# A change to a kernel

A Trainium2 kernel in raw Bass. Each change is traced through the code before it is run; then its result is given, and at the end why.

## The inputs

The reference program's inputs, by name, type and shape:

~~~text
L0_attn_x: float32 [4, 512, 512]
L0_attn_Wq: float32 [512, 2048]
L0_attn_Wk: float32 [512, 2048]
L0_attn_Wv: float32 [512, 2048]
L0_attn_Wa: float32 [512, 2048]
L0_attn_ba: float32 [2048]
L0_attn_Wb: float32 [512, 16]
L0_attn_bb: float32 [16]
L0_attn_Wg: float32 [512, 2048]
L0_attn_Wo: float32 [2048, 512]
L0_attn_cqw: float32 [2048, 1, 4]
L0_attn_cqb: float32 [2048]
L0_attn_ckw: float32 [2048, 1, 4]
L0_attn_ckb: float32 [2048]
L0_attn_cvw: float32 [2048, 1, 4]
L0_attn_cvb: float32 [2048]
L0_attn_ln_w: float32 [128]
L0_attn_ln_b: float32 [128]
L0_ffn_W_up: float32 [2048, 512]
L0_ffn_W_gate: float32 [2048, 512]
L0_ffn_W_down: float32 [512, 2048]
~~~

## The kernel

This version passes the check below. Parts that the changes do not touch are left out, as marked.

~~~python
import numpy as np
import concourse.bass as bass
from concourse import mybir
from contextlib import ExitStack
F32 = mybir.dt.float32
F32R = mybir.dt.float32r
ALU = mybir.AluOpType
ACT = mybir.ActivationFunctionType
AX = mybir.AxisListType
P = 128
B, S, HID = 4, 512, 512
NH, DV, KW = 16, 128, 4
E = 2048
HB = NH * B
CH = 32
NCH = S // CH
BL = 8
NBL = CH // BL
PAIRS = BL * (BL - 1) // 2
# ... lines 20 to 34 left out
    def sem(self, name):
        return self.ctx.enter_context(self.nc.semaphore(f"{self.phase}_{name}"))
# ... lines 37 to 41 left out
def projections(nc, x, w_mats, ba, wb, bb, conv_w, conv_b, scr):
    with ExitStack() as ctx:
# ... lines 44 to 55 left out
        outs = {n: m.sb(f"o_{n}", [P, NCH, B, CH]) for n in ("q", "k", "ng", "vt", "A", "g")}
# ... lines 57 to 65 left out
        s_x = [m.sem(f"x{i}") for i in range(4)]
# ... lines 67 to 78 left out
        s_y = m.sem("y")
# ... lines 80 to 86 left out
        s_ng = m.sem("ng")
# ... lines 88 to 90 left out
        s_st = {n: m.sem(f"st_{n}") for n in ("q", "k", "ng", "vt", "A", "g", "r")}
# ... lines 92 to 104 left out
        def _(sp):
            for i in range(NT):
                if i >= 4:
                    sp.wait_ge(s_xt, i - 3)
                sp.dma_start(x_in[:, i % 4, :, :], x_rows[i, :, :].rearrange("p (k d) -> p k d", k=KT)).then_inc(s_x[i % 4], 16)
# ... lines 110 to 130 left out
            def head(h, first, left):
                if not first:
                    sp.wait_ge(s_st["ng"], 16 * h)
                sp.dma_start(outs["ng"][:, :, :, :].rearrange("p c b t -> p (c b t)"),
# ... lines 135 to 138 left out
                store("ng")
# ... lines 140 to 163 left out
        def _(pool):
# ... lines 165 to 175 left out
            def head(h, first):
                n = [0]
                def step(ins):
# ... lines 179 to 181 left out
                def mul(out, in0, in1, after=None):
                    if after:
                        pool.wait_ge(s_pr, N_PR * h + after)
                    return step(nc.gpsimd.tensor_tensor(out, in0, in1, ALU.mult))
# ... lines 186 to 191 left out
                step(nc.gpsimd.memset(to(tI, mid), 1.0))
                step(nc.gpsimd.tensor_copy(to(tI, mid - 1), at(av, mid - 1)))
# ... lines 194 to 196 left out
                step(nc.gpsimd.tensor_copy(to(tI, 5), at(ra, 4)))
# ... lines 198 to 200 left out
                step(nc.gpsimd.tensor_copy(to(tA, 2), at(ra, 3)))
                k = mul(to(tA, 0), to(tA, 1), at(ra, 1), k)
                step(nc.gpsimd.tensor_copy(to(tA, 4), at(av, 4)))
# ... lines 204 to 213 left out
                step(nc.gpsimd.tensor_copy(rv[:, 1, :, :, 0:1], rv[:, 0, :, :, 0:1]))
# ... lines 215 to 219 left out
        def _(act):
# ... lines 221 to 236 left out
            def head(h, first, more):
# ... lines 238 to 242 left out
                def rows(mat):
# ... lines 244 to 247 left out
                    for b in range(B):
                        act.wait_ge(s_mm, TILES * h + PER_MAT * mat + b + 1)
                        nc.scalar.activation(y[YB[mat]][:, b, KW - 1:], bank[PER_MAT * mat + b][:, :], ACT.Copy).then_inc(s_y, 1)
# ... lines 251 to 286 left out
        def _(pe):
            pe.wait_ge(s_id, 2)
            for i in range(NT):
                pe.wait_ge(s_x[i % 4], 16 * (i // 4 + 1))
# ... lines 291 to 296 left out
            def product(out, mat, b):
                passes = [(w_hi, x_hi), (w_hi, x_lo), (w_lo, x_hi)]
                for k in range(KT):
                    for n, (w, xx) in enumerate(passes):
                        last = nc.tensor.matmul(out, w[:, mat, k, :], xx[:, k, b * S:(b + 1) * S],
# ... lines 302 to 307 left out
            def head(h, first):
                for mat in range(5):
                    pe.wait_ge(s_wlo, 5 * h + mat + 2)
                    for b in range(B):
                        j = PER_MAT * mat + b
                        before = j - 5
                        if before < 0 and j == 0:
                            if not first:
                                pe.wait_ge(s_y, 12 * h)
# ... lines 317 to 320 left out
                        else:
                            pe.wait_ge(s_y, 12 * h + before - PER_MAT + 1)
# ... lines 323 to 327 left out
        def _(dve):
# ... lines 329 to 344 left out
            def scaled_v(h):
                dve.wait_ge(s_silu, 3 * h + 1)
                dve.wait_ge(s_pr, N_PR * (h + 1))
                for b in range(B):
                    out = outs["vt"][:, :, b, :]
                    last = nc.vector.scalar_tensor_tensor(out=out, in0=tile(cv[CV[V]], b), scalar=float(DV) ** 0.5, in1=out,
                                                          op0=ALU.mult, op1=ALU.mult)
                last.then_inc(s_vt, 1)
            def head(h, first, more):
# ... lines 354 to 357 left out
                def taps_of(mat):
                    n = CV[mat]
                    dve.wait_ge(s_y, 12 * h + 4 * n + 4)
# ... lines 361 to 368 left out
                    nc.vector.tensor_scalar(out, yy[:, :, KW - 1:], tap(KW - 1), bias, ALU.mult, ALU.add).then_inc(s_tap, 1)
                    for k in range(KW - 1):
                        dve.wait_ge(s_tap, 12 * h + KW * n + k + 1)
                        nc.vector.scalar_tensor_tensor(out=out, in0=yy[:, :, k:k + S], scalar=tap(k), in1=out,
                                                       op0=ALU.mult, op1=ALU.add).then_inc(s_tap, 1)
                    split(mat)
                for b in range(B):
                    dve.wait_ge(s_mm, TILES * h + PER_MAT * A + b + 1)
                    nc.vector.tensor_scalar(av[:, b, :], bank[PER_MAT * A + b][:, :], ba_sb[:, bass.ds(h, 1)], Z_MIN,
                                            ALU.add, ALU.max).then_inc(s_z, 1)
                dve.wait_ge(s_exp, h + 1)
                nc.vector.tensor_scalar(ra[:, :, :], ra[:, :, :], 1.0, None, ALU.add).then_inc(s_ra, 1)
                dve.wait_ge(s_ra, h + 1)
                dve.wait_ge(s_bb, 16 * h + 16)
                for b in range(B):
                    out = outs["ng"][:, :, b, :]
                    last = nc.vector.scalar_tensor_tensor(out=out, in0=tile(ra, b), scalar=-1.0 / DV, in1=out,
                                                          op0=ALU.mult, op1=ALU.mult)
                last.then_inc(s_ng, 1)
                split(A)
                taps_of(V)
                taps_of(Q)
                scaled_v(h)
                taps_of(K)
                split(G)
            head(0, True, True)
            with dve.Fori(1, NH - 1) as h:
                head(h, False, True)
            head(NH - 1, False, False)
def recurrence(nc, scr):
    GR = HB // 4
    off = [sum(BL - 1 - i for i in range(j)) for j in range(BL)]
    HALF, QUART = HB // 2, HB // 4
    with ExitStack() as ctx:
        m = Mem(nc, ctx, "pb")
        kq = [m.sb(f"kq{i}", [P, 2, HB, CH]) for i in range(2)]
        ng = m.sb("ng", [P, HB, CH])
        rr = [m.sb(f"rr{i}", [P, 2, HB, NBL]) for i in range(2)]
        vt = m.sb("vt", [P, HB, CH])
        W = m.sb("W", [P, HB, CH])
        O = [m.sb(f"O{i}", [P, HB, CH]) for i in range(2)]
        X = m.sb("X", [P, HB, CH])
        XT = m.sb("XT", [P, GR, P])
        KTr = m.sb("KT", [P, GR, P])
        Gm = m.sb("Gm", [P, GR, 2, 4, CH])
        mask = m.sb("mask", [P, 2, 4, CH])
        crow = m.sb("crow", [P, HALF, P])
        UT = m.sb("UT", [P, HB, P])
        gst = m.sb("gst", [CH, 2, 512])
        gb = [m.sb(f"gb{i}", [P, HB, PAIRS]) for i in range(NBL)]
        tmp = m.sb("tmp", [P, HB, BL - 1])
        ident = m.sb("ident", [P, P])
        warm = m.sb("warm", [P, 512], mybir.dt.bfloat16)
        ps = [m.ps(f"ps{i}") for i in range(8)]
        psT, psD, wx = ps[0:2], ps[2:6], ps[6:8]
        w_of = [t[:, 0:HALF * BL].rearrange("p (h t) -> p h t", t=BL) for t in wx]
        x_of = [t[:, HALF * BL:2 * HALF * BL].rearrange("p (h t) -> p h t", t=BL) for t in wx]
        s_id = m.sem("id")
        s_mask = m.sem("mask")
        s_kq = [m.sem(f"kq{i}") for i in range(2)]
        s_ngl = m.sem("ngl")
        s_rl = [m.sem(f"rl{i}") for i in range(2)]
        s_vl = m.sem("vl")
        s_crl = m.sem("crl")
        s_cr = m.sem("cr")
        s_cw = m.sem("cw")
        s_xc = m.sem("xc")
        s_gw = [m.sem(f"gw{i}") for i in range(2)]
        s_gc = m.sem("gc")
        s_gb = [m.sem(f"gb{i}") for i in range(NBL)]
        s_tp = m.sem("tp")
        s_te = m.sem("te")
        s_dp = m.sem("dp")
        s_de = m.sem("de")
# ... lines 443 to 448 stand in the diff
        s_tk = m.sem("tk")
        s_wn = m.sem("wn")
        s_rs = m.sem("rs")
        s_us = m.sem("us")
        s_os = [m.sem(f"os{i}") for i in range(2)]
        T_START, T_CH = 12, 32
        T_GRAM = [4, 9, 12, 13]
        T_KT = [20, 21, 26, 27]
        T_XT, T_XT_LAST = [0, 5, 10, 14, 18, 22, 28, 30], [0, 4, 8, 10, 12, 14, 16, 18]
        t_xt = lambda n, hf, more: (T_XT if more else T_XT_LAST)[2 * n + hf]
        t_later = lambda hf, more: 2 + (5 if more else 4) * hf
        t_first = lambda hf: 16 + 8 * hf
        D_START, D_CH = 10, 32
        d_cross = lambda n, hf, more: 26 + hf if n == NBL - 1 and more else 2 * n + hf
# ... lines 463 to 475 stand in the diff
                sp.dma_start(flat(dst), flat(scr[name][c, :, :, :])).then_inc(sem, 16)
            def load_kq(c, p):
                load(kq[p][:, 0, :, :], "k", c, s_kq[p])
                load(kq[p][:, 1, :, :], "q", c, s_kq[p])
                for i in range(2):
                    sp.dma_start(flat(rr[p][:, i, :, :]), scr["r"][i, c, :, :, :, :].rearrange("p h b n -> p (h b n)")).then_inc(s_rl[p], 16)
            def load_crow(c, hf):
                sp.dma_start(flat(crow[:, :, :]), scr["crow"][c, HALF * hf:HALF * (hf + 1), :].rearrange("h v -> (h v)").partition_broadcast(P)).then_inc(s_crl, 16)
            def write_gram(c, at, j):
                sp.wait_ge(s_te, at + 1 + 4)
                sp.dma_start(scr["gram"][c, 0:CH * HB * CH].rearrange("(j x) -> j x", j=CH)[:, 512 * j:512 * j + 512],
                             gst[:, j % 2, :]).then_inc(s_gw[j % 2], 16)
            def compact(c):
                for k in range(2):
                    sp.wait_ge(s_gw[k], 32 * (c + 1))
                row = HB * CH
                with nc.allow_non_contiguous_dma(reason="compaction to the pairs, once per chunk"):
                    for j in range(BL - 1):
                        first = j * row + j + 1
                        src = scr["gram"][c, first:first + NBL * (BL * row + BL)].rearrange("(n s) -> n s", n=NBL)[:, 0:row]
                        sp.dma_start(scr["pairs"][c, :, :, off[j]:off[j + 1]],
                                     src.rearrange("n (h t) -> n h t", t=CH)[:, :, 0:BL - 1 - j]).then_inc(s_gc, 16)
            def load_gb(c, n):
                sp.dma_start(flat(gb[n][:, :, :]), scr["pairs"][c, n, :, :].rearrange("h k -> (h k)").partition_broadcast(P)).then_inc(s_gb[n], 16)
            def chunk(c, p, more, more2):
                at = T_START + T_CH * c
                if more:
                    write_gram(c + 1, at + T_GRAM[0], 0)
                    write_gram(c + 1, at + T_GRAM[1], 1)
                    sp.wait_ge(s_us, 8 * c + 4)
                    load_crow(c, 1)
                    write_gram(c + 1, at + T_GRAM[2], 2)
                    write_gram(c + 1, at + T_GRAM[3], 3)
                    compact(c + 1)
                    sp.wait_ge(s_wv, 2 * c + 2)
                    load(vt[:, :, :], "vt", c + 1, s_vl)
                    sp.wait_ge(s_gc, 16 * (BL - 1) * (c + 2))
# ... lines 513 to 531 stand in the diff
            load_kq(0, 0)
            sp.dma_start(all_decays, scr["r"][1, :, :, :, :, :].rearrange("c p h b n -> p c (h b n)")).then_inc(s_cr, 16)
            for j in range(4):
                write_gram(0, j, j)
            load(vt[:, :, :], "vt", 0, s_vl)
            compact(0)
            load(ng[:, :, :], "ng", 0, s_ngl)
            sp.wait_ge(s_gc, 16 * (BL - 1))
            for n in range(NBL):
                load_gb(0, n)
            sp.wait_ge(s_te, 8 + 4)
            sp.dma_start(scr["crow"].rearrange("c h v -> h c v"), decay_rows).then_inc(s_cw, 16)
            load_kq(1, 1)
            sp.wait_ge(s_cw, 16)
            load_crow(0, 0)
            with sp.Fori(0, NCH // 2 - 1) as i:
                for p in range(2):
                    chunk(i * 2 + p, p, True, True)
            chunk(NCH - 2, 0, True, False)
            chunk(NCH - 1, 1, False, False)
            for p in range(2):
                sp.wait_ge(s_os[p], 8 * NCH + 16 * p)
        def over_chunks(eng, chunk):
            with eng.Fori(0, NCH // 2 - 1) as i:
                for p in range(2):
                    chunk(i * 2 + p, i, p, True)
            chunk(NCH - 2, NCH // 2 - 1, 0, True)
            chunk(NCH - 1, NCH // 2 - 1, 1, False)
        @block.gpsimd
        def _(pool):
            tt = nc.gpsimd.tensor_tensor
            make_identity(nc, pool, ident, s_id)
# ... lines 564 to 570 stand in the diff
            nc.gpsimd.affine_select(out=mask[:, :, :, :], in_=mask[:, :, :, :], compare_op=ALU.is_ge, fill=0.0, base=0,
                                    pattern=[[0, 2], [-CH, 4], [0, CH]], channel_multiplier=1).then_inc(s_mask, 1)
            pool.wait_ge(s_mask, 2)
            nc.gpsimd.affine_select(out=mask[:, 0, :, :], in_=mask[:, 0, :, :], compare_op=ALU.is_ge, fill=0.0, base=0,
                                    pattern=[[CH, 4], [1, CH]], channel_multiplier=-1).then_inc(s_mask, 1)
            rows = mask[:, 1, :, :].rearrange("p i (n t) -> p i n t", t=BL)
            nc.gpsimd.affine_select(out=rows, in_=rows, compare_op=ALU.is_ge, fill=0.0, base=BL - 1,
                                    pattern=[[CH, 4], [BL, NBL], [0, BL]], channel_multiplier=-1).then_inc(s_mask, 1)
            def masked(made, w, hf):
                pool.wait_ge(s_te, made + 4)
                for a, steps in enumerate(window(w)):
                    gm = Gm[:, 8 * hf:8 * hf + 8, a, :, steps]
                    by = mask[:, a, :, steps].unsqueeze(1).broadcast_to([P, 8, 4, steps.stop - steps.start])
                    tt(gm, gm, by, ALU.mult).then_inc(s_gm, 1)
            def decay(e):
                uu = UT[:, 8 * e:8 * e + 8, :]
                tt(uu, uu, crow[:, 8 * (e % 4):8 * (e % 4) + 8, :], ALU.mult).then_inc(s_us, 1)
            def less_v(c, at, hf):
                pool.wait_ge(s_vl, 16 * c + 16)
# ... lines 590 to 596 stand in the diff
                    pool.wait_ge(s_crl, 32 * c + 16)
# ... lines 598 to 621 stand in the diff
            over_chunks(pool, chunk)
        @block.scalar
        def _(act):
            def copy_t(at, j, out):
# ... lines 626 to 632 stand in the diff
                    act.wait_ge(s_gw[j % 2], 16 * (2 * c + j // 2))
                act.wait_ge(s_tp, at + t + 1)
                nc.scalar.activation(gst[:, j % 2, :], psT[t % 2][0:CH, :], ACT.Copy).then_inc(s_te, 1)
            def copy_key(at, first, w, hf):
                for j in range(2):
                    act.wait_ge(s_tp, at + first + j + 1)
                    src = psT[(first + j) % 2][:, :].rearrange("p (g a i t) -> p g a i t", g=4, a=2, i=4)
                    g = 8 * hf + 4 * j
                    for a, steps in enumerate(window(w)):
                        part = slice(16 - (steps.stop - steps.start), 16)
                        last = nc.scalar.activation(Gm[:, g:g + 4, a, :, steps], src[:, :, 1 - a, :, part], ACT.Copy)
                    last.then_inc(s_te, 1)
            def chunk(c, i, p, more):
                at = T_START + T_CH * c
                def copy_kt(j):
                    copy_t(at, T_KT[j], KTr[:, 4 * j:4 * j + 4, :])
                for n in range(NBL):
                    for hf in range(2):
                        copy_x(c, n, hf)
                        for j in range(2):
                            g = 8 * hf + 4 * j
                            copy_t(at, t_xt(n, hf, more) + j, XT[:, g:g + 4, :])
                        if n == 0:
                            copy_key(at, t_later(hf, more), 1, hf)
                        if not more:
                            continue
                        if n == 0:
                            copy_gram(at, T_GRAM[hf], hf, c + 1)
                        if (n, hf) == (1, 0):
                            copy_gram(at, T_GRAM[2], 2, c + 1)
                            copy_gram(at, T_GRAM[3], 3, c + 1)
                        if (n, hf) == (1, 1):
                            copy_key(at, t_first(0), 0, 0)
                        if (n, hf) == (2, 0):
                            copy_kt(0)
                            copy_kt(1)
                        if (n, hf) == (2, 1):
                            copy_key(at, t_first(1), 0, 1)
                            copy_kt(2)
                            copy_kt(3)
            for j in range(4):
                copy_gram(0, j, j, 0, True)
            for j in range(4):
                act.wait_ge(s_tp, 4 + j + 1)
                nc.scalar.activation(decay_rows[:, 4 * j:4 * j + 4, :], psT[j % 2][0:HB, :].rearrange("p (c v) -> p c v", c=4), ACT.Copy).then_inc(s_te, 1)
            for hf in range(2):
                copy_key(0, 8 + 2 * hf, 0, hf)
            over_chunks(act, chunk)
        @block.tensor
        def _(pe):
            pe.wait_ge(s_id, 3)
            def bank_t(at, j):
                pe.wait_ge(s_te, at + j + 3)
                return psT[j % 2]
            def bank_d(at, j):
                pe.wait_ge(s_de, at + j + 1)
                return psD[j % 4]
            def busy(bank, count):
                for _ in range(count):
                    nc.tensor.matmul(bank[:, :], warm[:, 0:P], warm[:, :], start=True, stop=True)
            def transposes(at, j, srcs):
# ... lines 694 to 696 left out
                last.then_inc(s_tp, 1)
            def gram(at, t, p, j):
# ... lines 699 to 702 left out
                last.then_inc(s_tp, 1)
            def key_products(at, first, p, w, hf):
                for j in range(2):
# ... lines 706 to 710 left out
                    last.then_inc(s_tp, 1)
            def state_products(at, d, p, j, by=1, fill=0):
# ... lines 713 to 717 left out
                last.then_inc(s_dp, by)
            def chunk(c, i, p, more):
                at_t, at_d = T_START + T_CH * c, D_START + D_CH * c
                def x_transposes(n, hf):
                    if FILL[2 * n + hf]:
                        busy(bank_t(at_t, t_xt(n, hf, more)), FILL[2 * n + hf])
                    pe.wait_ge(s_xc, 2 * (NBL * c + n) + hf + 1)
                    if n:
                        pe.wait_ge(s_rs, 6 * c + 2 * (n - 1) + hf + 1)
                    for j in range(2):
                        g = 8 * hf + 4 * j
                        transposes(at_t, t_xt(n, hf, more) + j, [flat(X[:, 4 * g + 4 * q:4 * g + 4 * q + 4, :]) for q in range(4)])
                def cross(n, hf):
# ... lines 731 to 733 left out
                    pe.wait_ge(s_te, at_t + t_xt(n, hf, more) + 2 + 4)
# ... lines 735 to 740 left out
                    last.then_inc(s_dp, 1)
                def state(r):
                    pe.wait_ge(s_te, at_t + t_xt(NBL - 1, r // 2, more) + r % 2 + 1 + 4)
                    for together in ((0, 1), (2, 3)):
                        pe.wait_ge(s_de, at_d + D_STATE[r] + together[-1] + 1)
                        banks = {i: psD[(D_STATE[r] + i) % 4] for i in together}
                        for q in range(4):
                            for i in together:
# ... lines 749 to 751 left out
                                if q == 3:
                                    last.then_inc(s_dp, 1)
                def key_transposes(j):
                    transposes(at_t, T_KT[j], [flat(kq[p][:, 0, 4 * g:4 * g + 4, :]) for g in range(4 * j, 4 * j + 4)])
                for n in range(NBL if not more else NBL - 1):
                    for hf in range(2):
# ... lines 758 to 770 left out
                        if (n, hf) == (1, 1):
                            key_products(at_t, t_first(0), 1 - p, 0, 0)
                        if (n, hf) == (2, 0):
                            key_transposes(0)
                            key_transposes(1)
                        if (n, hf) == (2, 1):
                            key_products(at_t, t_first(1), 1 - p, 0, 1)
                            key_transposes(2)
                            key_transposes(3)
                if more:
                    x_transposes(NBL - 1, 0)
                    busy(bank_d(at_d, D_STATE[0]), 4)
                    state(0)
                    x_transposes(NBL - 1, 1)
                    state(1)
                    for r in range(2):
                        pe.wait_ge(s_de, at_d + D_STATE[r] + 4 + 4)
                        for j in (2 * r, 2 * r + 1):
                            state_products(at_d, D_S[j], 1 - p, j, fill=1)
                        state(2 + r)
                    for hf in range(2):
                        busy(bank_d(at_d, d_cross(NBL - 1, hf, more)), 2)
                        cross(NBL - 1, hf)
                    for j in range(4, 8):
                        state_products(at_d, D_S[j], 1 - p, j, fill=2)
            pe.wait_ge(s_kq[0], 32)
            for j in range(4):
                gram(0, j, 0, j)
            pe.wait_ge(s_te, 4)
            for j in range(4):
                state_products(D_START - D_CH, D_S_FIRST[j], 0, j, by=3 if j == 3 else 1)
            pe.wait_ge(s_cr, 16)
            for j in range(NCH // 4):
                bank = bank_t(0, 4 + j)
                for q in range(4):
                    decays = all_decays[:, 4 * j + q, :].rearrange("p (h n) -> p h n", n=NBL)[:, :, NBL - 1]
                    last = nc.tensor.transpose(bank[0:HB, q * P:(q + 1) * P], decays, ident[:, :])
                last.then_inc(s_tp, 1)
            for hf in range(2):
                key_products(0, 8 + 2 * hf, 0, 0, hf)
            for j in range(4, 8):
                state_products(D_START - D_CH, D_S_FIRST[j], 0, j)
            over_chunks(pe, chunk)
        @block.vector
        def _(dve):
            tt = nc.vector.tensor_tensor
            blocks = lambda t: t.rearrange("p h (n t) -> p h n t", t=BL)
            groups = lambda t: t.rearrange("p (g i) t -> p g i t", i=4)
            def tile(at, j):
                dve.wait_ge(s_dp, at + j + 1)
                return psD[j % 4]
            def start(at, d, p, j, by=1):
                hf, q = j // 4, j % 4
                src = tile(at, d)[:, :].rearrange("p (h a t) -> p h a t", h=8, a=2)
                hs = slice(8 * j, 8 * j + 8)
                cr = rr[p][:, 1, hs, :].unsqueeze(3).broadcast_to([P, 8, NBL, BL])
                tt(w_of[hf][:, 8 * q:8 * q + 8, :], src[:, :, 0, 0:BL], rr[p][:, 1, hs, 0:1].broadcast_to([P, 8, BL]), ALU.mult)
                tt(blocks(W[:, hs, :])[:, :, 1:, :], blocks(src[:, :, 0, :])[:, :, 1:, :], cr[:, :, 1:, :], ALU.mult)
                tt(blocks(O[p][:, hs, :]), blocks(src[:, :, 1, :]), cr, ALU.mult).then_inc(s_de, by)
            def first_v(at, d, c, hf):
                dve.wait_ge(s_vl, 16 * c + 16)
# ... lines 832 to 862 stand in the diff
                    src = tile(at, d_cross(n, hf, more))[:, :].rearrange("p (g a i t) -> p g a i t", g=8, a=2, i=4)
                    hs = slice(HALF * hf, HALF * (hf + 1))
                    if n + 1 < NBL:
                        rb = groups(rr[p][:, 0, hs, n + 1:n + 2]).broadcast_to([P, 8, 4, BL])
                        tt(groups(w_of[hf]), src[:, :, 1, :, :], rb, ALU.mult).then_inc(s_tk, 1)
                    oo = groups(O[p][:, hs, BL * n:BL * (n + 1)])
                    tt(oo, oo, src[:, :, 0, :, :], ALU.add).then_inc(s_de, 1)
                    if n + 1 < NBL:
                        dve.wait_ge(s_tk, 6 * c + 2 * n + hf + 1)
                        dve.wait_ge(s_wv, 2 * c + hf + 1)
                        tt(w_of[hf], w_of[hf], W[:, hs, BL * (n + 1):BL * (n + 2)], ALU.add).then_inc(s_wn, 1)
                def state(r):
                    dve.wait_ge(s_us, 8 * c + 2 * (r + 1))
                    for i in range(4):
                        uu = UT[:, 16 * r:16 * r + 16, :].rearrange("p (q i) v -> p q i v", i=4)[:, :, i, :]
                        tt(uu, uu, tile(at, D_STATE[r] + i)[:, :].rearrange("p (q v) -> p q v", q=4), ALU.add).then_inc(s_de, 1)
                for j in range(4, 8):
                    start(at - D_CH, D_S[j], p, j)
                first_v(at - D_CH, D_S[7], c, 1)
                for n in range(NBL):
                    for hf in range(2):
                        if n:
                            cross(n - 1, hf)
                        if n or hf:
                            solve(c, n, hf)
                if not more:
                    cross(NBL - 1, 0)
                    cross(NBL - 1, 1)
                    return
                state(0)
                state(1)
                dve.wait_ge(s_rl[1 - p], 32 * (i + p) + 32)
                dve.wait_ge(s_os[1 - p], 16 * (i + 1))
                for r in range(2):
                    start(at, D_S[2 * r], 1 - p, 2 * r)
# ... lines 898 to 904 stand in the diff
            dve.wait_ge(s_rl[0], 32)
# ... lines 906 to 912 stand in the diff
    with ExitStack() as ctx:
        m = Mem(nc, ctx, "pc")
        wo_more = [m.sb(f"wo_in{i}", [P, 4, HID]) for i in range(2)]
        wo_hi = m.sb("wo_hi", [P, NH, HID], F32R)
        wo_lo = m.sb("wo_lo", [P, NH, HID], F32R)
        o_in = [m.sb(f"o_in{i}", [P, NH, CT]) for i in range(2)]
        g_first = m.sb("g_first", [P, NH, CT])
        a_first = m.sb("a_first", [P, NH, CT])
        x_in = [m.sb(f"x_in{i}", [P, HID]) for i in range(2)]
        nrm = m.sb("nrm", [P, NH, DV])
        og = [m.sb(f"og{i}", [P, NH, CT]) for i in range(2)]
        og_hi = [m.sb(f"og_hi{i}", [P, NH, CT], F32R) for i in range(2)]
        og_lo = m.sb("og_lo", [P, NH, CT], F32R)
        lnw = m.sb("lnw", [P, 1])
        lnb = m.sb("lnb", [P, 1])
        eps = m.sb("eps", [P, 1])
        ident = m.sb("ident", [P, P])
        sums = m.sb("sums", [P, NH])
        mu = m.sb("mu", [P, NH])
        nmu = m.sb("nmu", [P, NH])
        ssq = m.sb("ssq", [P, NH])
        dev = m.sb("dev", [P, NH])
        rstd = m.sb("rstd", [P, NH])
        shift = m.sb("shift", [P, NH])
        rs = m.sb("rs", [P, HID])
        bn = m.sb("bn", [P, 6])
        bn_all = m.sb("bn_all", [P, NCH, 6])
        none = m.sb("none", [P, 3])
        ps = [m.ps(f"ps{i}") for i in range(8)]
        s_c = m.sem("c")
        s_id = m.sem("id")
        s_wl = [m.sem(f"wl{i}") for i in range(4)]
        s_wh = m.sem("wh")
        s_wo = m.sem("wo")
        s_o = [m.sem(f"o{i}") for i in range(2)]
        s_a = [m.sem(f"a{i}") for i in range(2)]
        s_oa = m.sem("oa")
        s_g = [m.sem(f"g{i}") for i in range(2)]
        s_x = [m.sem(f"x{i}") for i in range(2)]
        s_t = m.sem("t")
        s_sum = m.sem("sum")
        s_mu = m.sem("mu")
        s_sq = m.sem("sq")
        s_dev = m.sem("dev")
        s_rstd = m.sem("rstd")
        s_shift = m.sem("shift")
        s_nv = m.sem("nv")
        s_na = m.sem("na")
        s_b = m.sem("b")
        s_ev = m.sem("ev")
        s_gm = m.sem("gm")
        s_hi = m.sem("hi")
        s_lo = m.sem("lo")
        s_p = m.sem("p")
        s_r = m.sem("r")
        s_res = m.sem("res")
        s_bn = m.sem("bn")
        s_st = m.sem("st")
        wo_in = [t[:, :, :].rearrange("p (h y) t -> p h (y t)", h=4) for t in (og[0], g_first)] + [t[:, :, :] for t in wo_more]
# ... lines 972 to 977 left out
        def _(sp):
            flat = lambda t: t.rearrange("p h t -> p (h t)")
            def load(dst, name, c, sem):
                sp.dma_start(flat(dst[:, :, :]), flat(scr[name][c, :, :, :])).then_inc(sem, 16)
            def load_x(c, p):
                for b in range(B):
                    sp.dma_start(x_in[p][b * CH:(b + 1) * CH, :], x.rearrange("b (c t) d -> c b t d", t=CH)[c, b, :, :]).then_inc(s_x[p], 16)
            load(o_in[0], "o", 0, s_o[0])
            load(a_in[0], "A", 0, s_a[0])
# ... lines 987 to 990 left out
            load(o_in[1], "o", 1, s_o[1])
# ... lines 992 to 994 left out
            load(a_in[0], "A", 2, s_a[0])
            sp.wait_ge(s_t, 4)
            load(o_in[0], "o", 2, s_o[0])
            sp.wait_ge(s_wo, 8)
            load(g_in[0], "g", 0, s_g[0])
            sp.wait_ge(s_wo, 12)
            load(a_in[1], "A", 1, s_a[1])
            sp.wait_ge(s_wo, 16)
            load(g_in[1], "g", 1, s_g[1])
            sp.wait_ge(s_t, 8)
            load(o_in[1], "o", 3, s_o[1])
            sp.wait_ge(s_gm, 4)
            load(g_in[0], "g", 2, s_g[0])
            sp.wait_ge(s_oa, 2)
            load(a_in[1], "A", 3, s_a[1])
            sp.wait_ge(s_oa, 3)
            load(a_in[0], "A", 4, s_a[0])
            def loads(k, p, left):
                if left >= 4:
                    sp.wait_ge(s_t, 4 * k + 12)
                    load(o_in[p], "o", k + 4, s_o[p])
                if left >= 3:
                    sp.wait_ge(s_gm, 4 * k + 8)
                    load(g_in[1 - p], "g", k + 3, s_g[1 - p])
# ... lines 1019 to 1021 left out
                if left >= 5:
                    sp.wait_ge(s_oa, k + 4)
                    load(a_in[1 - p], "A", k + 5, s_a[1 - p])
# ... lines 1025 to 1030 left out
        def _(pool):
# ... lines 1032 to 1036 left out
            def scaled(c, i, p):
                pool.wait_ge(s_o[p], 16 * i + 16)
                pool.wait_ge(s_a[p], 16 * i + 16)
                nc.gpsimd.tensor_tensor(o_in[p][:, :, :], o_in[p][:, :, :], a_in[p], ALU.mult).then_inc(s_oa, 1)
# ... lines 1041 to 1143 left out
        def _(dve):
            dve.wait_ge(s_c, 33)
            def means(c):
                for j in range(4):
                    dve.wait_ge(s_t, 4 * c + j + 1)
                    nc.vector.tensor_reduce(sums[:, 4 * j:4 * j + 4], ps[j][:, :].rearrange("p (h v) -> p h v", h=4), AX.X, ALU.add).then_inc(s_sum, 1)
                dve.wait_ge(s_sum, 4 * c + 4)
                nc.vector.tensor_scalar(nmu[:, :], sums[:, :], -1.0 / DV, None, ALU.mult).then_inc(s_mu, 1)
                nc.vector.tensor_scalar(mu[:, :], sums[:, :], 1.0 / DV, None, ALU.mult).then_inc(s_mu, 1)
            def normal(c, first=False):
# ... lines 1154 to 1156 left out
                nc.vector.tensor_tensor(shift[:, :], nmu[:, :], rstd[:, :], ALU.mult).then_inc(s_shift, 1)
                for j in range(2, 4):
                    for h in range(4 * j, 4 * j + 4):
                        last = nc.vector.tensor_scalar(nrm[:, h, :], ps[j][:, (h % 4) * P:(h % 4 + 1) * P], mu[:, h:h + 1], rstd[:, h:h + 1],
                                                       ALU.subtract, ALU.mult)
                    last.then_inc(s_nv, 1)
            def gate(c, i, p):
                dve.wait_ge(s_g[p], 16 * i + 16)
                for j in range(4):
                    dve.wait_ge(s_ev, 4 * c + j + 1)
                    nc.vector.tensor_tensor(four(og[p], j), four(og[p], j), g_in[p][:, 4 * j:4 * j + 4, :].rearrange("p h t -> p (h t)"), ALU.mult).then_inc(s_gm, 1)
# ... lines 1168 to 1171 left out
            def residual(c, i, p):
                dve.wait_ge(s_p, c + 1 + 2)
                dve.wait_ge(s_x[p], 64 * i + 64)
                dve.wait_ge(s_st, c + 1)
                nc.vector.tensor_tensor(rs[:, :], ps[6 + p][:, :], x_in[p][:, :], ALU.add).then_inc(s_r, 1)
                dve.wait_ge(s_r, c + 1 + 2)
                nc.vector.bn_stats(bn[:, :], rs[:, :]).then_inc(s_bn, 1)
                nc.vector.tensor_tensor(res[:, bass.ds(c, 1), :], ps[6 + p][:, :].unsqueeze(1), x_in[p][:, :].unsqueeze(1), ALU.add).then_inc(s_res, 1)
# ... lines 1180 to 1214 left out
def ternary(nc, mats, tern, scales):
    NP = E * HID // P // HID
    COUNT = float(E * HID)
    with ExitStack() as ctx:
# ... lines 1219 to 1287 left out
        def _(dve):
            for i in range(3):
                dve.wait_ge(s_abs, 4 * i + 4)
                nc.vector.tensor_reduce(tot[:, i:i + 1], part[:, i, :], AX.X, ALU.add).then_inc(s_tot, 1)
                dve.wait_ge(s_sum, i + 1)
                nc.vector.tensor_scalar(scales[:, i:i + 1], ps[i % 2][:, 0:1], 1.0 / COUNT, 1e-8, ALU.mult, ALU.add).then_inc(s_sc, 1)
                dve.wait_ge(s_sc, 3 * i + 1)
                nc.vector.tensor_scalar(half[:, i, 0:1], scales[:, i:i + 1], 0.5, None, ALU.mult).then_inc(s_sc, 1)
                nc.vector.tensor_scalar(half[:, i, 1:2], scales[:, i:i + 1], -0.5, None, ALU.mult).then_inc(s_sc, 1)
# ... lines 1297 to 1310 left out
def feed_forward(nc, tern, scales, res, stat, out):
    EB = E // 512
    with ExitStack() as ctx:
# ... lines 1314 to 1349 left out
        s_rs = m.sem("rs")
        s_y = m.sem("y")
# ... lines 1352 to 1356 left out
        def _(sp):
            with sp.Fori(0, NCH // 2) as i:
                for p in range(2):
                    c = i * 2 + p
                    sp.wait_ge(s_y, c + 1)
# ... lines 1362 to 1410 left out
        def _(pe):
# ... lines 1412 to 1419 left out
            def up_gate(c, p, e):
                pe.wait_ge(s_xl, c + 1)
                pe.wait_ge(s_h, EB * c + e + (2 - 1))
                for n in range(2):
                    for k in range(KT):
                        for q, xx in enumerate((xT_hi[p], xT_lo[p])):
                            last = nc.tensor.matmul(ps[2 * (e % 2) + n][:, :], xx[:, k, :], tern[n][:, k, e * 512:(e + 1) * 512],
# ... lines 1427 to 1467 left out
        def _(dve):
# ... lines 1469 to 1474 left out
            def x1(c, p):
                nc.vector.tensor_scalar(x1s[p][:, :], tile(res, c), stat[:, bass.ds(c, 1), 0:1].rearrange("p o d -> p (o d)"),
                                        rstd[:, bass.ds(c, 1)], ALU.subtract, ALU.mult).then_inc(s_x1, 1)
# ... lines 1478 to 1480 left out
            def hidden(c, e):
                dve.wait_ge(s_si, EB * c + e + 1)
                nc.vector.scalar_tensor_tensor(out=hid[e % 2][:, :], in0=ps[2 * (e % 2) + 1][:, :], scalar=scales[:, 1:2], in1=sil[e % 2][:, :],
                                               op0=ALU.mult, op1=ALU.mult).then_inc(s_h, 1)
# ... lines 1485 to 1487 left out
            def output(c, i, p):
# ... lines 1489 to 1491 left out
                nc.vector.scalar_tensor_tensor(out=ys[p][:, :], in0=ps[6][:, :], scalar=scales[:, 2:3], in1=x1s[p][:, :],
                                               op0=ALU.mult, op1=ALU.add).then_inc(s_r, 1)
# ... lines 1494 to 1521 left out
            def last_norm(c, p):
                dve.wait_ge(s_sd, c + 2)
                nc.vector.reciprocal(rs[:, :], sd[:, :]).then_inc(s_rs, 1)
                dve.wait_ge(s_rs, c + 1)
                nc.vector.tensor_scalar(ys[p][:, :], ys[p][:, :], mv[:, 0:1], rs[:, 0:1], ALU.subtract, ALU.mult).then_inc(s_y, 1)
# ... lines 1527 to 1536 left out
def layer(nc, x, Wq, Wk, Wv, Wa, ba, Wb, bb, Wg, Wo, cqw, cqb, ckw, ckb, cvw, cvb, ln_w, ln_b, W_up, W_gate, W_down, out):
    scr = {n: nc.dram_tensor(f"scratch_{n}", (NCH, P, NH, CT), F32, kind="Internal").ap() for n in ("q", "k", "ng", "vt", "A", "g", "o")}
    scr["beta"] = nc.dram_tensor("scratch_beta", (NH, TOK), F32, kind="Internal").ap()
    scr["r"] = nc.dram_tensor("scratch_r", (2, NCH, P, NH, B, NBL), F32, kind="Internal").ap()
    scr["crow"] = nc.dram_tensor("scratch_crow", (NCH, HB, P), F32, kind="Internal").ap()
    scr["gram"] = nc.dram_tensor("scratch_gram", (NCH, (BL - 1) * HB * CH + NBL * (BL * HB * CH + BL)), F32, kind="Internal").ap()
    scr["pairs"] = nc.dram_tensor("scratch_pairs", (NCH, NBL, HB, PAIRS), F32, kind="Internal").ap()
# ... lines 1544 to 1572 left out
~~~

## The check

Each version is built for the chip and then run in the instruction-level simulator with its race detector on. The run must end, and the outputs must be finite and agree with the reference within bounds. A version can fail by a data race, a semaphore race, a deadlock, NaN or inf, wrong values, a read of memory that it has not written, or a refusal by the build. The simulator fills memory that was never written with NaN and refuses most reads of bytes that still belong to an earlier tile.

## Change 1, to the kernel above

~~~diff
--- before.py
+++ after.py
@@ -443,6 +443,8 @@
         s_gm = m.sem("gm")
         s_w = m.sem("w")
         s_x = m.sem("x")
+        s_y = m.sem("y")
+        s_m = m.sem("m")
         s_mul = m.sem("mul")
         s_add = m.sem("add")
         s_wv = m.sem("wv")
@@ -463,13 +465,13 @@
         D_STATE = [6, 10, 16, 22]
         D_S = [14, 15, 20, 21, 28, 29, 30, 31]
         D_S_FIRST = [22, 23, 24, 25, 28, 29, 30, 31]
-        FILL = [0, 0, 0, 2, 4, 0, 2, 10]
+        FILL = [0, 0, 0, 0, 2, 0, 2, 4]
         all_decays = Gm[:, :, :, :, :].rearrange("p g a i t -> p (g a i t)").rearrange("p (c x) -> p c x", c=NCH)
         decay_rows = crow[0:HB, 0:NCH, :]
         block = ctx.enter_context(nc.Block())
         flat = lambda t: t.rearrange("p h t -> p (h t)")
         window = lambda w: (slice(16 * w, 16 * w + 16), slice(max(16 * w - BL, 0), 16 * w + BL))
-        solved = lambda c, n: 4 * BL * (NBL * c + n + 2)
+        solved = lambda c, n: 4 * (NBL * c + n + 2)
         @block.sync
         def _(sp):
             def load(dst, name, c, sem):
@@ -513,19 +515,20 @@
                     for n in range(2):
                         sp.wait_ge(s_x, solved(c, n))
                         load_gb(c + 1, n)
+                if more:
+                    sp.wait_ge(s_x, solved(c, 2))
+                    load_gb(c + 1, 2)
+                    sp.wait_ge(s_y, 2 * NBL * (c + 1))
+                    load(ng[:, :, :], "ng", c + 1, s_ngl)
                 if more2:
+                    sp.wait_ge(s_tp, at + T_KT[3] + 1)
+                    sp.wait_ge(s_wn, 6 * c + 6)
+                    sp.wait_ge(s_rs, 6 * c + 6)
+                    load_kq(c + 2, p)
                     sp.wait_ge(s_us, 8 * (c + 1))
                     load_crow(c + 1, 0)
                 if more:
-                    sp.wait_ge(s_x, solved(c, 2))
-                    load_gb(c + 1, 2)
-                if more2:
-                    sp.wait_ge(s_tp, at + T_KT[3] + 1)
-                    sp.wait_ge(s_wn, 6 * c + 6)
-                    load_kq(c + 2, p)
-                if more:
                     sp.wait_ge(s_x, solved(c, 3))
-                    load(ng[:, :, :], "ng", c + 1, s_ngl)
                     load_gb(c + 1, 3)
                 sp.wait_ge(s_de, D_START + D_CH * c + d_cross(NBL - 1, 1, more) + 1 + 4)
                 sp.dma_start(flat(scr["o"][c, :, :, :]), flat(O[p][:, :, :])).then_inc(s_os[p], 16)
@@ -564,7 +567,7 @@
             nc.gpsimd.memset(warm[:, :], 1.0).then_inc(s_id, 1)
             nc.gpsimd.memset(UT[:, :, :], 0.0).then_inc(s_te, 4)
             nc.gpsimd.memset(O[1][:, :, :], 0.0).then_inc(s_os[1], 16)
-            nc.gpsimd.memset(X[:, :, :], 0.0).then_inc(s_x, 4 * BL)
+            nc.gpsimd.memset(X[:, :, :], 0.0).then_inc(s_x, 4)
             nc.gpsimd.memset(tmp[:, :, :], 0.0).then_inc(s_de, 4)
             nc.gpsimd.memset(mask[:, :, :, :], 1.0).then_inc(s_mask, 1)
             pool.wait_ge(s_mask, 1)
@@ -590,7 +593,16 @@
                 pool.wait_ge(s_de, at + 4)
                 ww = W[:, HALF * hf:HALF * (hf + 1), BL:]
                 tt(ww, ww, vt[:, HALF * hf:HALF * (hf + 1), BL:], ALU.subtract).then_inc(s_wv, 1)
+            def with_gates(c, n):
+                pool.wait_ge(s_ngl, 16 * (c + 1))
+                pool.wait_ge(s_gb[n], 16 * (c + 1))
+                for t in range(BL - 1):
+                    w = BL - 1 - t
+                    pairs = gb[n][:, :, off[t]:off[t] + w]
+                    last = tt(pairs, pairs, ng[:, :, BL * n + t + 1:BL * (n + 1)], ALU.mult)
+                last.then_inc(s_m, 1)
             def chunk(c, i, p, more):
+                with_gates(c, 0)
                 less_v(c, D_START + D_CH * c - 6, 0)
                 pool.wait_ge(s_rl[p], 32 * i + 32)
                 if more:
@@ -598,24 +610,29 @@
                     pool.wait_ge(s_dp, D_START + D_CH * c - 6)
                     decay(0)
                     decay(1)
-                for n in range(NBL):
+                less_v(c, D_START + D_CH * c, 1)
+                with_gates(c, 1)
+                for n in range(NBL - 1):
                     for hf in range(2):
-                        if n + 1 < NBL:
-                            pool.wait_ge(s_tp, T_START + T_CH * c + t_xt(n, hf, more) + 2)
-                            xx = X[:, HALF * hf:HALF * (hf + 1), 0:BL * (n + 1)]
-                            by = rr[p][:, 0, HALF * hf:HALF * (hf + 1), n + 1:n + 2].broadcast_to([P, HALF, BL * (n + 1)])
-                            tt(xx, xx, by, ALU.mult).then_inc(s_rs, 1)
-                        if (n, hf) == (0, 0):
-                            less_v(c, D_START + D_CH * c, 1)
+                        pool.wait_ge(s_tp, T_START + T_CH * c + t_xt(n, hf, more) + 2)
+                        xx = X[:, HALF * hf:HALF * (hf + 1), 0:BL * (n + 1)]
+                        by = rr[p][:, 0, HALF * hf:HALF * (hf + 1), n + 1:n + 2].broadcast_to([P, HALF, BL * (n + 1)])
+                        tt(xx, xx, by, ALU.mult).then_inc(s_rs, 1)
                         if n == 0:
                             masked(T_START + T_CH * c + t_later(hf, more) + 2, 1, hf)
-                        if (n, hf) in ((1, 1), (2, 1)) and more:
-                            masked(T_START + T_CH * c + t_first(n - 1) + 2, 0, n - 1)
-                        if n + 1 < NBL and more:
-                            if (n, hf) == (1, 0):
-                                pool.wait_ge(s_crl, 32 * c + 32)
-                                pool.wait_ge(s_dp, D_START + D_CH * c)
-                            decay(2 + 2 * n + hf)
+                            if more:
+                                decay(2 + hf)
+                        if (n, hf) == (1, 0):
+                            with_gates(c, 2)
+                        if (n, hf) == (1, 1):
+                            with_gates(c, 3)
+                if more:
+                    pool.wait_ge(s_crl, 32 * c + 32)
+                    pool.wait_ge(s_dp, D_START + D_CH * c)
+                    for e in range(4, 8):
+                        decay(e)
+                    for hf in range(2):
+                        masked(T_START + T_CH * c + t_first(hf) + 2, 0, hf)
             pool.wait_ge(s_mask, 4)
             for hf in range(2):
                 masked(8 + 2 * hf + 2, 0, hf)
@@ -626,7 +643,7 @@
                 act.wait_ge(s_tp, at + j + 1)
                 nc.scalar.activation(out, psT[j % 2][:, :].rearrange("p (g k) -> p g k", g=4), ACT.Copy).then_inc(s_te, 1)
             def copy_x(c, n, hf):
-                act.wait_ge(s_x, 4 * BL * (NBL * c + n + 1) + 2 * BL * (hf + 1))
+                act.wait_ge(s_x, 4 * (NBL * c + n + 1) + 2 * (hf + 1))
                 nc.scalar.activation(X[:, HALF * hf:HALF * (hf + 1), BL * n:BL * (n + 1)], x_of[hf], ACT.Copy).then_inc(s_xc, 1)
             def copy_gram(at, t, j, c, fresh=False):
                 if j >= 2 or not fresh:
@@ -832,31 +849,29 @@
                 dve.wait_ge(s_de, at + d + 1 + 4)
                 tt(w_of[hf], w_of[hf], vt[:, HALF * hf:HALF * (hf + 1), 0:BL], ALU.subtract).then_inc(s_w, 1)
             def solve(c, n, hf):
-                m28 = 28 * (NBL * c + n) + 14 * hf
-                x0 = 4 * BL * (NBL * c + n + 1) + 2 * BL * hf
+                k = 2 * (NBL * c + n) + hf
                 if n == 0:
                     dve.wait_ge(s_w, 2 * c + hf + 1)
                 else:
                     dve.wait_ge(s_wn, 6 * c + 2 * (n - 1) + hf + 1)
-                dve.wait_ge(s_gb[n], 16 * (c + 1))
+                if n == 0:
+                    dve.wait_ge(s_ngl, 16 * (c + 1))
+                ws, xs = w_of[hf], x_of[hf]
+                tt(xs, ws, ng[:, HALF * hf:HALF * (hf + 1), BL * n:BL * (n + 1)], ALU.mult).then_inc(s_y, 1)
+                dve.wait_ge(s_m, NBL * c + n + 1)
+                dve.wait_ge(s_y, k + 1)
                 quarters = [(q, slice(QUART * q, QUART * (q + 1)), slice(QUART * (2 * hf + q), QUART * (2 * hf + q + 1))) for q in range(2)]
-                ws, xs = w_of[hf], x_of[hf]
-                for t in range(BL):
-                    step = BL * n + t
+                for t in range(BL - 1):
                     w = BL - 1 - t
                     for q, qs, hs in quarters:
                         if t:
-                            dve.wait_ge(s_add, m28 + 2 * (t - 1) + q + 1)
-                        tt(xs[:, qs, t], ng[:, hs, step], ws[:, qs, t], ALU.mult).then_inc(s_x, 1)
-                    if not w:
-                        break
-                    for q, qs, hs in quarters:
-                        dve.wait_ge(s_x, x0 + 2 * t + q + 1)
+                            dve.wait_ge(s_add, 12 * k + 2 * (t - 1) + q + 1)
                         tt(tmp[:, hs, 0:w], gb[n][:, hs, off[t]:off[t] + w], xs[:, qs, t:t + 1].broadcast_to([P, QUART, w]),
                            ALU.mult).then_inc(s_mul, 1)
                     for q, qs, hs in quarters:
-                        dve.wait_ge(s_mul, m28 + 2 * t + q + 1)
-                        tt(ws[:, qs, t + 1:BL], ws[:, qs, t + 1:BL], tmp[:, hs, 0:w], ALU.add).then_inc(s_add, 1)
+                        dve.wait_ge(s_mul, 14 * k + 2 * t + q + 1)
+                        done, by = (s_add, 1) if w > 1 else (s_x, 1)
+                        tt(xs[:, qs, t + 1:BL], xs[:, qs, t + 1:BL], tmp[:, hs, 0:w], ALU.add).then_inc(done, by)
             def chunk(c, i, p, more):
                 at = D_START + D_CH * c
                 def cross(n, hf):
@@ -898,7 +913,6 @@
                     start(at, D_S[2 * r + 1], 1 - p, 2 * r + 1)
                     state(2 + r)
                 first_v(at, D_S[3], c + 1, 0)
-                dve.wait_ge(s_ngl, 16 * c + 32)
                 solve(c + 1, 0, 0)
                 cross(NBL - 1, 0)
                 cross(NBL - 1, 1)
@@ -906,7 +920,6 @@
             for j in range(4):
                 start(D_START - D_CH, D_S_FIRST[j], 0, j, 3 if j == 3 else 1)
             first_v(D_START - D_CH, D_S_FIRST[3], 0, 0)
-            dve.wait_ge(s_ngl, 16)
             solve(0, 0, 0)
             over_chunks(dve, chunk)
 def attention_out(nc, x, wo, ln_w, ln_b, scr, res, stat):
~~~

### Trace

**Step 1. Hunks in order.**
- New semaphores `s_y` and `s_m`.
- `FILL` is reduced, which changes the counts of warm matmuls into psT banks. `solved` drops its factor BL.
- SP `chunk`: the `ng` load moves ahead, on `s_y`. `load_kq` moves before `load_crow(c+1,0)` and gains a wait on `s_rs`.
- The X memset adds 4 to `s_x`.
- Pool: new `with_gates` scales `gb[n]` by `ng`. `less_v(...,1)`, decays 4 to 7 and the first-window masks move.
- ACT `copy_x`: new `s_x` count.
- DVE `solve`: rewritten to work in `x_of`. The `s_gb` wait leaves DVE and the `s_ngl` waits move inside `solve`.

**Step 2. Algebra and shapes.** The old code computed x_t = ng_t·w_t and then w_s += g(t,s)·x_t. The new code starts with x_s = ng_s·w_s, scales g(t,s) by ng_s, and adds g·x_t to x_s. These are equal apart from rounding.
In `with_gates`, t=0 has w=7: pairs columns 0:7 against `ng` columns 8n+1:8n+8, width 7. At t=3, w=4 and 8n+4:8n+8 is width 4. At t=6, w=1 and 8n+7:8n+8 is width 1. Both have HB=64 heads. The factor belongs to the target step s, as it must.

**Step 3. Operands.** `tt(xs, ws, ng...)` has one PSUM input and one SBUF input, fp32, with PSUM output. The product reads `gb` and one PSUM tensor; the add reads `xs` and SBUF `tmp`. No instruction has two PSUM inputs. Pool touches only `gb` and `ng`, both SBUF. Legal.

**Step 4. Counts of `s_x`.** Each solve adds 2, both at t=6 where w=1. The memset adds 4. After solve k = 2(4c+n)+hf the value is 4+2(k+1).
- k=0: 6. `copy_x(0,0,0)` waits 4+2=6.
- k=7: 20. `copy_x(0,3,1)` waits 16+4=20, and `solved(0,3)`=4·5=20.
- c=15, n=3, hf=1, k=127: 260. `copy_x` waits 4·64+4=260.

Could DVE increments stand in for the memset's 4? DVE can add only 4 (two solves) before it needs ACT's copies through PE, and 6 is the smallest wait. No.

**Step 5. Counts of `s_add`, `s_mul`, `s_y`.** `s_add` advances for t=0..5, two quarters each, so 12 per solve. At t=6, q=1 the wait is 12k+12, already issued at t=5. `s_mul` has seven rounds of two, 14 per solve, and the last wait is 14k+14. `s_y` gains 1 per solve, and the wait is k+1. All are met by earlier instructions, with no later producer needed.

**Step 6. Same-engine data in `solve`.** The VectorE page in the Trainium skill says the DRAIN does not make a read after a write safe, so each needs a wait. The first product follows `dve.wait_ge(s_y, k + 1)`. For t≥1, `s_add` covers both the column read as `xs[t]` and the `xs` to be added again, per quarter. `tmp` is covered by `s_mul`. Overwriting `tmp` at t+1 follows the previous add, by the same `s_add` wait.
The last add reports on `s_x`, which DVE never waits on. Is the next use of that `tmp` half ordered? For n≥1, `cross(n-1,hf)` waits on `s_dp`; PE's cross waited on `s_te`, and ACT's copies followed `copy_x`, which waited on `s_x`. For `solve(c+1,0,0)`, `state(0)` supplies the same chain, since PE waits on `t_xt(NBL-1, 0)`. For hf=1 the chain runs through `cross(NBL-1,1)`. Closed.

**Step 7. New early overwrite of all of `x_of[hf]`.** Does ACT still read the bank when the `s_y` multiply writes it? The chains of step 6 put `copy_x` of the same half first. The halves are banks ps[6] and ps[7], so ACT on one and DVE on the other do not meet.

**Step 8. `gb` between Pool, DVE and DMA.** Pool waits `s_gb[n]` ≥ 16(c+1), scales, and increments `s_m` on the last of seven disjoint multiplies. Does the last cover the first six? By the GPSIMD page in the Trainium skill, a core starts N+1 when its share of N is done, and completion needs all eight cores; so it does. DVE waits `s_m` ≥ 4c+n+1, in the order n=0,1,2,3 in which Pool increments. Refill for c+1 waits `solved(c,n)`, after DVE's reads. Each load is scaled once: a second scaling of the same bytes would need a repeated call, and there are four calls per chunk, the last chunk included.

**Step 9. `ng` refill.** SP waits `s_y` ≥ 8(c+1), which is k=8c+7, `solve(c,3,1)`'s multiply, DVE's last read. Could Pool still be reading for `with_gates(c,3)`? That multiply is issued after `solve(c,3,0)` waited on `s_m` ≥ 4c+4, so Pool had finished. `solve(c+1,0,0)` waits `s_ngl` ≥ 16(c+2), and so does Pool. For c=15, `more` in chunk 14 supplies the load.

**Step 10. `load_kq` moved ahead of the `s_us` wait.** rr[p] is read by Pool's six multiplies (`s_rs` ≥ 6c+6), by DVE's cross (`s_tk`, then `s_wn` ≥ 6c+6), and by DVE's `start` calls, earlier in DVE order. kq[p] is last read among the printed PE lines by `key_transposes(3)`, waited through `s_tp` at T_KT[3]+1. The new `s_rs` wait replaces what `s_us` formerly implied.

**Step 11. Deadlock search.** Does `with_gates(c,0)` at the front of Pool's chunk block something it needs? It needs `ng`, hence `solve(c-1,3,1)`, whose Pool inputs (`s_m` 4c, `s_rs`) precede it. SP reaches that load after `solved(c-1,2)`, with no wait on later Pool work.
`less_v(c,...,1)` waits on DVE's `start` for j=4..7, which follows `solve(c,0,0)`; that needs only `with_gates(c,0)` and `s_w`, already issued. With c=0 the order is the same.
`with_gates(c,3)` waits for a gb load ending SP's chunk c-1, whose `s_us` ≥ 8c comes from the preceding Pool chunk. Decays 4 to 7 need `load_crow(c,1)`, which needs `s_us` ≥ 8c+4 and the first two grams. Decays 0 to 3 come first. Gram needs no late decay.

**Step 12. Delayed decays and masks.** Decays still run in order 0 to 7, so `state(r)`'s `8*c + 2*(r+1)` keeps its meaning. `load_crow(c+1,0)` waits all eight. Masks keep their order: later 0, later 1, first 0, first 1, each still after its `s_te`. PE's wait on `s_gm` is on lines left out; the order of increments is unchanged, and no printed ACT line waits on masks.

**Step 13. `FILL`.** Index 3 becomes 0, which removes a `busy` and its `bank_t`. The body of `transposes` is left out, but other entries are already 0 and use the same call. The rest are smaller counts of start/stop matmuls whose result is overwritten.

**Step 14. Weighing.** Nothing found breaks a count, an order or a shape. The riskiest new access is the DMA into `ng` against Pool's reads; `sp.wait_ge(s_y, 2 * NBL * (c + 1))` closes it together with DVE's `s_m` wait in `solve(c,3,0)`. The remaining doubt is PE's hidden `s_gm` wait. The forecast is a pass.

Verdict before the run: it passes the check (chance of passing: 86 in 100).

### Result

The version passed the check. It also gave the right result on a Trainium2 chip.

## Why change 1 passed

A near version failed with a data race:

~~~text
RaceCondition: Single-core race (core 0)
WRITE(pb_rr0) without proper synchronization with prior op READ(pb_rr0) which is Pool instruction #406, but this WRITE is only synchronized with Pool instructions through #405. The current op is SDMA packets on HWDGE queue of SP (qSPDynamicHW) engines 0,1,2,3,4,5,6,7,8,9,10,11,12,13,14,15 (#300 on engine 0).
Prior Instruction I-2366 :  PL TensorTensor wait:S[pb_tp]>=R[Pool_tmp_2363] out=[dt.float32@pb_X_set:[[2048, 128], [32, 32], [1, 24]]] in=[dt.float32@pb_X_set:[[2048, 128], [32, 32], [1, 24]], dt.float32@pb_rr0_set+3:[[512, 128], [4, 32], [0, 24]]] op=AluOpType.mult  update:S[pb_rs]++1
[cut]
~~~

From that version to this one:

~~~diff
--- before.py
+++ after.py
@@ -524,4 +524,5 @@
                     sp.wait_ge(s_tp, at + T_KT[3] + 1)
                     sp.wait_ge(s_wn, 6 * c + 6)
+                    sp.wait_ge(s_rs, 6 * c + 6)
                     load_kq(c + 2, p)
                     sp.wait_ge(s_us, 8 * (c + 1))
~~~

`load_kq(c + 2, p)` refills `kq[p]` and `rr[p]`. Pool's scaling multiplies read `rr[p]`, the last two at n=2, which raise `s_rs` to 6c+5 and 6c+6. Before the change, the load followed `sp.wait_ge(s_us, 8 * (c + 1))`. In the old loop `decay(7)` came after the last multiply, so that wait covered them. Now the load comes ahead of it, and `sp.wait_ge(s_rs, 6 * c + 6)` takes its place.

The near version lacks only that line. Its message names the pair: the SP-queue write to `pb_rr0` against a Pool multiply on X columns 0:24 with `rr0_set+3`, which is n=2, hf=0. The remaining waits do not reach it. `s_wn` at 6c+6 follows crosses whose X transposes needed only `s_rs` 6c+4. "Through #405" fits the last multiply of `with_gates(c, 3)`, likely reached through `s_m` and `s_y`; Pool issues the n=2 multiplies after it.

The deciding rule comes from the message and the code: a DMA overwrite must be ordered after every earlier read, and Pool's queue order past the observed count gives SP nothing. The unprotected version was not run on a chip; this one gave the right result there.

The trace in hindsight. Step 10 decided it: it names Pool's six multiplies and the `s_rs` wait that replaces `s_us`, though it does not show why `s_wn` is too weak. Step 14 ranks the `ng` load as riskiest; that access is closed as step 9 says.

Step 13 is false in "The rest are smaller counts": index 4 goes 4 to 2 and index 7 goes 10 to 4, but index 6 stays 2.

Steps 10, 12 and 13 rested partly on left-out PE lines: the last reads of `kq[p]`, the `s_gm` wait and the body of `transposes`. The pass settles those doubts for the simulator, and the chip run gave right values. The counts for `s_x`, `s_y`, `s_add`, `s_mul` and `s_m` recount correctly.

To carry over. When a DMA refill is moved ahead of a semaphore wait, list every reader of each refilled buffer and check that the remaining waits reach the last read, including readers the passed-over wait covered only through another engine's issue order.
